# Moving the expert-mask rows, the scan's row of ones and the output-bias rows of the FFN from the vector engine to GpSimd in the last batch

A Trainium2 kernel in raw Bass, reviewed for correctness before it was run.

## The reference

~~~python
import numpy as np
import jax
import jax.numpy as jnp
def _softmax(x, axis=-1):
    return jax.nn.softmax(x, axis=axis)
def _gelu(x):
    return jax.nn.gelu(x, approximate=True)
def _silu(x):
    return jax.nn.silu(x)
def _sigmoid(x):
    return jax.nn.sigmoid(x)
def _layernorm(x, axis=-1, eps=1e-05):
    m = jnp.mean(x, axis=axis, keepdims=True)
    v = jnp.var(x, axis=axis, keepdims=True)
    return (x - m) / jnp.sqrt(v + eps)
def _scatter_add(tgt, idx, src, axis=0):
    return tgt.at[idx].add(src)
def _segment_sum(src, seg, n):
    return jax.ops.segment_sum(src, seg, n)
kernel_name = 'mk_prb_d1_jaxref_r8_5d59aa'
def setup_inputs(seed: int=0):
    np.random.seed(seed)
    _w = jnp.asarray
    def _L0_attn_setup():
        import jax, jax.numpy as jnp
        import numpy as np
        B, L, E, H, WINDOW = (4, 128, 128, 16, 4)
        D = E // H
        SCALING = D ** (-0.5)
        def _get_relative_embeddings(emb, length):
            pad_length = max(length - (WINDOW + 1), 0)
            if pad_length > 0:
                emb = jnp.pad(emb, ((0, 0), (pad_length, pad_length), (0, 0)))
            start = max(WINDOW + 1 - length, 0)
            return emb[:, start:start + 2 * length - 1]
        def _rel_to_abs(x):
            bh, length, _ = x.shape
            x = jnp.pad(x, ((0, 0), (0, 0), (0, 1)))
            xf = x.reshape(bh, length * 2 * length)
            xf = jnp.pad(xf, ((0, 0), (0, length - 1)))
            xfin = xf.reshape(bh, length + 1, 2 * length - 1)
            return xfin[:, :length, length - 1:]
        def _abs_to_rel(x):
            bh, length, _ = x.shape
            x = jnp.pad(x, ((0, 0), (0, 0), (0, length - 1)))
            xf = x.reshape(bh, length * (2 * length - 1))
            xf = jnp.pad(xf, ((0, 0), (length, 0)))
            xfin = xf.reshape(bh, length, 2 * length)
            return xfin[:, :, 1:]
        key = jax.random.key(seed)
        ks = jax.random.split(key, 12)
        s = E ** (-0.5)
        return {'hidden_states': jax.random.normal(ks[0], (B, L, E), dtype=jnp.float32), 'Wq': jax.random.normal(ks[1], (E, E), dtype=jnp.float32) * s, 'bq': jnp.zeros((E,), dtype=jnp.float32), 'Wk': jax.random.normal(ks[2], (E, E), dtype=jnp.float32) * s, 'bk': jnp.zeros((E,), dtype=jnp.float32), 'Wv': jax.random.normal(ks[3], (E, E), dtype=jnp.float32) * s, 'bv': jnp.zeros((E,), dtype=jnp.float32), 'Wo': jax.random.normal(ks[4], (E, E), dtype=jnp.float32) * s, 'bo': jnp.zeros((E,), dtype=jnp.float32), 'emb_rel_k': jax.random.normal(ks[5], (1, 2 * WINDOW + 1, D), dtype=jnp.float32) * SCALING, 'emb_rel_v': jax.random.normal(ks[6], (1, 2 * WINDOW + 1, D), dtype=jnp.float32) * SCALING}
    _L0_attn_in = _L0_attn_setup()
    def _L0_ffn_setup():
        import jax, jax.numpy as jnp
        import numpy as np
        TOPK = 2
        CAPACITY_FACTOR = 1.0
        EPS = 1e-06
        B, S, D = (4, 512, 128)
        E = 8
        SUB_H = 256 // E
        key = jax.random.key(seed)
        ks = jax.random.split(key, 7)
        x = jax.random.normal(ks[0], (B, S, D), dtype=jnp.float32)
        w_gate_w = jax.random.normal(ks[1], (D, E), dtype=jnp.float32) * 0.02
        w_gate_b = jnp.zeros((E,), jnp.float32)
        W1 = jax.random.normal(ks[2], (E, D, SUB_H), dtype=jnp.float32) * 0.02
        b1 = jnp.zeros((E, SUB_H), jnp.float32)
        W2 = jax.random.normal(ks[3], (E, SUB_H, D), dtype=jnp.float32) * 0.02
        b2 = jnp.zeros((E, D), jnp.float32)
        return {'x': x, 'w_gate_w': w_gate_w, 'w_gate_b': w_gate_b, 'W1': W1, 'b1': b1, 'W2': W2, 'b2': b2}
    _L0_ffn_in = _L0_ffn_setup()
    _d = {'L0_attn_hidden_states': _L0_attn_in['hidden_states'], 'L0_attn_Wq': _L0_attn_in['Wq'], 'L0_attn_bq': _L0_attn_in['bq'], 'L0_attn_Wk': _L0_attn_in['Wk'], 'L0_attn_bk': _L0_attn_in['bk'], 'L0_attn_Wv': _L0_attn_in['Wv'], 'L0_attn_bv': _L0_attn_in['bv'], 'L0_attn_Wo': _L0_attn_in['Wo'], 'L0_attn_bo': _L0_attn_in['bo'], 'L0_attn_emb_rel_k': _L0_attn_in['emb_rel_k'], 'L0_attn_emb_rel_v': _L0_attn_in['emb_rel_v'], 'L0_ffn_w_gate_w': _L0_ffn_in['w_gate_w'], 'L0_ffn_w_gate_b': _L0_ffn_in['w_gate_b'], 'L0_ffn_W1': _L0_ffn_in['W1'], 'L0_ffn_b1': _L0_ffn_in['b1'], 'L0_ffn_W2': _L0_ffn_in['W2'], 'L0_ffn_b2': _L0_ffn_in['b2']}
    _x0 = _d['L0_attn_hidden_states']
    _d['L0_attn_hidden_states'] = jax.random.normal(jax.random.fold_in(jax.random.key(seed), 1), (8, 512, 128), dtype=_x0.dtype)
    del _x0
    return _d
def reference(L0_attn_hidden_states, L0_attn_Wq, L0_attn_bq, L0_attn_Wk, L0_attn_bk, L0_attn_Wv, L0_attn_bv, L0_attn_Wo, L0_attn_bo, L0_attn_emb_rel_k, L0_attn_emb_rel_v, L0_ffn_w_gate_w, L0_ffn_w_gate_b, L0_ffn_W1, L0_ffn_b1, L0_ffn_W2, L0_ffn_b2):
    def _L0_attn_ref(hidden_states, Wq, bq, Wk, bk, Wv, bv, Wo, bo, emb_rel_k, emb_rel_v):
        import jax, jax.numpy as jnp
        import numpy as np
        B, L, E, H, WINDOW = (4, 128, 128, 16, 4)
        D = E // H
        SCALING = D ** (-0.5)
        def _get_relative_embeddings(emb, length):
            pad_length = max(length - (WINDOW + 1), 0)
            if pad_length > 0:
                emb = jnp.pad(emb, ((0, 0), (pad_length, pad_length), (0, 0)))
            start = max(WINDOW + 1 - length, 0)
            return emb[:, start:start + 2 * length - 1]
        def _rel_to_abs(x):
            bh, length, _ = x.shape
            x = jnp.pad(x, ((0, 0), (0, 0), (0, 1)))
            xf = x.reshape(bh, length * 2 * length)
            xf = jnp.pad(xf, ((0, 0), (0, length - 1)))
            xfin = xf.reshape(bh, length + 1, 2 * length - 1)
            return xfin[:, :length, length - 1:]
        def _abs_to_rel(x):
            bh, length, _ = x.shape
            x = jnp.pad(x, ((0, 0), (0, 0), (0, length - 1)))
            xf = x.reshape(bh, length * (2 * length - 1))
            xf = jnp.pad(xf, ((0, 0), (length, 0)))
            xfin = xf.reshape(bh, length, 2 * length)
            return xfin[:, :, 1:]
        bsz, tgt_len, _ = hidden_states.shape
        def shape(t):
            return t.reshape(bsz, tgt_len, H, D).transpose(0, 2, 1, 3).reshape(bsz * H, tgt_len, D)
        q = shape((hidden_states @ Wq + bq) * SCALING)
        k = shape(hidden_states @ Wk + bk)
        v = shape(hidden_states @ Wv + bv)
        src_len = k.shape[1]
        attn_weights = jnp.einsum('btd,bsd->bts', q, k)
        rel_k = _get_relative_embeddings(emb_rel_k, src_len)
        rel_logits = jnp.einsum('btd,md->btm', q, rel_k[0])
        attn_weights = attn_weights + _rel_to_abs(rel_logits)
        attn_probs = jax.nn.softmax(attn_weights, axis=-1)
        attn_output = jnp.einsum('bts,bsd->btd', attn_probs, v)
        rel_v = _get_relative_embeddings(emb_rel_v, src_len)
        rel_weights = _abs_to_rel(attn_probs)
        attn_output = attn_output + jnp.einsum('btm,md->btd', rel_weights, rel_v[0])
        out = attn_output.reshape(bsz, H, tgt_len, D).transpose(0, 2, 1, 3).reshape(bsz, tgt_len, E)
        return out @ Wo + bo
    def _L0_ffn_ref(x, w_gate_w, w_gate_b, W1, b1, W2, b2):
        import jax, jax.numpy as jnp
        import numpy as np
        TOPK = 2
        CAPACITY_FACTOR = 1.0
        EPS = 1e-06
        B, S, D = (4, 512, 128)
        E = 8
        SUB_H = 256 // E
        Bx, Sx, Dx = x.shape
        Ex = w_gate_b.shape[0]
        K = Sx // 2
        capacity = int(CAPACITY_FACTOR * Bx)
        gate_scores = jax.nn.softmax(x @ w_gate_w + w_gate_b, axis=-1)
        _, top_idx = jax.lax.top_k(gate_scores, TOPK)
        mask = jax.nn.one_hot(top_idx, Ex, dtype=gate_scores.dtype).sum(axis=-2)
        masked = gate_scores * mask
        denom = masked.sum(axis=0, keepdims=True) + EPS
        route = masked / denom * capacity
        route_eb = jnp.transpose(route, (2, 0, 1))
        _, seq_ids = jax.lax.top_k(route_eb, K)
        seq_ids = jnp.sort(seq_ids, axis=-1)
        xg = jax.vmap(lambda idx: jnp.take_along_axis(x, idx[..., None], axis=1))(seq_ids)
        h = jnp.einsum('ebkd,edh->ebkh', xg, W1) + b1[:, None, None, :]
        h = jax.nn.gelu(h, approximate=False)
        o = jnp.einsum('ebkh,ehd->ebkd', h, W2) + b2[:, None, None, :]
        flat_ids = (jnp.arange(Bx)[None, :, None] * Sx + seq_ids).reshape(-1)
        outs = jnp.zeros((Bx * Sx, Dx), x.dtype).at[flat_ids].add(o.reshape(-1, Dx))
        return outs.reshape(Bx, Sx, Dx)
    x = L0_attn_hidden_states
    xn = _layernorm(x, axis=-1)
    x = x + _L0_attn_ref(xn, L0_attn_Wq, L0_attn_bq, L0_attn_Wk, L0_attn_bk, L0_attn_Wv, L0_attn_bv, L0_attn_Wo, L0_attn_bo, L0_attn_emb_rel_k, L0_attn_emb_rel_v) + _L0_ffn_ref(xn, L0_ffn_w_gate_w, L0_ffn_w_gate_b, L0_ffn_W1, L0_ffn_b1, L0_ffn_W2, L0_ffn_b2)
    return x
_drawn_inputs = setup_inputs
def setup_inputs(seed=0):
    import zlib
    import numpy as np
    out = dict(_drawn_inputs(seed))
    spreads = {'L0_attn_bq': (0.0, 0.799),
     'L0_attn_bk': (0.0, 2.0),
     'L0_attn_bv': (0.0, 0.1),
     'L0_attn_bo': (0.0, 0.1),
     'L0_ffn_w_gate_b': (0.0, 0.1),
     'L0_ffn_b1': (0.0, 0.705),
     'L0_ffn_b2': (0.0, 0.1)}
    factors = {'L0_attn_emb_rel_k': 8.0, 'L0_attn_emb_rel_v': 8.0, 'L0_ffn_W1': 3.023}
    for name, (base, spread) in spreads.items():
        noise = np.random.default_rng([zlib.crc32(name.encode()), seed]).standard_normal(out[name].shape)
        drawn = base * np.exp(spread * noise) if base else spread * noise
        out[name] = jnp.asarray(drawn.astype(out[name].dtype))
    for name, factor in factors.items():
        out[name] = (out[name] * factor).astype(out[name].dtype)
    return out
~~~

## The kernel before

This version passed the check below.

Parts that the change does not touch are left out, as marked.

~~~python
import numpy as np
import concourse.bass as bass
from concourse import mybir
from contextlib import ExitStack
fp32 = mybir.dt.float32
bf16 = mybir.dt.bfloat16
int32 = mybir.dt.int32
ALU = mybir.AluOpType
ACT = mybir.ActivationFunctionType
AX = mybir.AxisListType
B, T, E, H = 8, 512, 128, 16
D = E // H
WINDOW = 4
J = 2 * WINDOW + 1
P = 128
TB = T // P
NEXP = 8
HID = 32
TOPK = 2
KEEP = T // 2
CAPACITY = float(B)
GATE_EPS = 1e-6
LN_EPS = 1e-5
SCALING = D ** -0.5
QUADS = 4
G = H // QUADS
UNITS = G * TB
NPROJ = 3 * E + NEXP
JH = J * H
PARTS = 3
QK_ROWS = PARTS * PARTS * D
C_ROW = QK_ROWS
BAND = P + 2 * WINDOW
NEG = -1e30
VW = 32
SEARCH_BITS = 31
TWO_ONES = 0x3F803F80
LATE = 4
FIRST_COLUMNS = (("ident", P), ("wcat", NPROJ), ("bqk", 2))
REST_COLUMNS = (("band", BAND), ("edge", 2 * JH), ("headmask", H), ("ek", J), ("ev", J * D),
                ("wo", E), ("earlier", NEXP * NEXP), ("batchmask", B), ("w1", NEXP * HID), ("b1", 2), ("w2", 2 * E), ("b2", E))
def build_program(nc, x_in, first_in, rest_in, brow_in, out):
    ctx = ExitStack()
    with ctx:
        def sb(name, shape, dt=fp32):
            return ctx.enter_context(nc.sbuf_tensor(name, shape, dt))
        def sem(name):
            return ctx.enter_context(nc.semaphore(name))
        def dram(name, shape, dt=fp32):
            return nc.dram_tensor(name, shape, dt, kind="Internal").ap()
# ... lines 51 to 98 left out
        Q = sb("Q", [P, QUADS, G, T], bf16)
        K = sb("K", [P, QUADS, G, T], bf16)
# ... lines 101 to 117 left out
        PT = sb("PT", [P, TB, G, T])
# ... lines 119 to 124 left out
        s_bank = [ctx.enter_context(nc.psum_tensor(f"s_bank{i}", [P, T], fp32)) for i in range(2)]
        st_bank = [ctx.enter_context(nc.psum_tensor(f"st_bank{i}", [P, T], fp32)) for i in range(2)]
        pv_bank = ctx.enter_context(nc.psum_tensor("pv_bank", [P, T], fp32))
        m0 = ctx.enter_context(nc.psum_tensor("m0", [P, T], fp32))
        m1 = ctx.enter_context(nc.psum_tensor("m1", [P, T], fp32))
        m2 = ctx.enter_context(nc.psum_tensor("m2", [P, T], fp32))
# ... lines 131 to 140 left out
        SROW = B * NEXP
        srow = gtmp[0:SROW, B * NEXP * HID // 2:]
        equal = srow[:, 0:T]
        ones_t = srow[:, T:2 * T]
        order = srow[:, 2 * T:3 * T]
        picked = srow[:, 3 * T:4 * T]
        g_den = sb("g_den", [P, TB, NEXP])
        route = sb("route", [P, TB, SROW])
        route_rows = sb("route_rows", [SROW, T])
        above = sb("above", [SROW, T], bf16)
        small = sb("small", [SROW, 8])
        cand = sb("cand", [SROW, 1], int32)
        drop = sb("drop", [SROW, 1], int32)
        sel = sb("sel", [P, T], bf16)
        sel_m1 = sb("sel_m1", [P, T], bf16)
        names = ("x0_in x_rest_in first_in rest_in brow_in pads_written zero_pad_ready rows_set scaled masks_ready block_ready setup_pool bias_ready "
                 "stats0_ready stats_ready eps0_ready eps_ready pow0_ready pow_ready "
                 "xn_ready xnT_ps xnT_ready xnT_saved xnT_back xnT_back_first pv_clear nat_ps nat_ready qkT_ps qkT_ready split_ready parts_saved kv_saved "
                 "v_near_in qk_prod_ready near_qk_ready rel_ps rel_ready near_ready gates_ready vaug_ready "
                 "st_ps exp_ready s_ps max_ready pv_ps pvT_ready o_ps o_raw_ready c_ready cT_ps cT_ready "
                 "near_c_ready near_p_ready near_v_ready near_den_ready "
                 "o_ready oT_ps oT_ready wo_ps x_res_ready dve_step pool_step "
                 "g_shift_ready g_exp_ready route_ready route_ps route_kept sel_ready b2_rows_ready h_ps g_ready y_ps ffn_ready out_even out_odd").split()
        S = {n: sem(n) for n in names}
        packed = [sem(f"packed{q}") for q in range(QUADS)]
        c_rows_in = [sem(f"c_rows_in{q}") for q in range(QUADS)]
        k_near_in = [sem(f"k_near_in{half}") for half in range(2)]
        PACK_DMAS = 2 + PARTS
        block = ctx.enter_context(nc.Block())
        def wait(eng, s, value):
            if isinstance(value, int) and value <= 0:
                return
            eng.wait_ge(s, value)
        class Steps:
            def __init__(self, eng, s):
                self.eng, self.s, self.n = eng, s, 0
            def did(self, ins):
                ins.then_inc(self.s, 1)
                self.n = self.n + 1
            def settle(self):
                self.eng.wait_ge(self.s, self.n)
        def at(b):
            return slice(b, b + 1) if isinstance(b, int) else bass.ds(b, 1)
        def span(start, size):
# ... lines 185 to 190 left out
        def _(sp):
            def load(dst, src, s):
                sp.dma_start(dst, src).then_inc(S[s], 16)
            xv = x_in.rearrange("b (n p) e -> b p n e", p=P)
            load(x_all[:, 0, :, :], xv[0], "x0_in")
# ... lines 196 to 203 left out
            def after(b, n=1):
                return (b[0], b[1] + n)
            def part(tensor, b, start=0, size=None):
                names = " ".join("abcdef"[:len(tensor.shape)])
                per = int(np.prod(tensor.shape[1:]))
# ... lines 209 to 214 left out
            def save_xnT(b):
                sp_wait(S["xnT_ready"], line(b, 1, 1))
                sp.dma_start(part(xnT_dram, b).rearrange("(p t) -> p t", t=T), xnT[:, :]).then_inc(S["xnT_saved"], 16)
            def save_kv(b):
                sp_wait(S["nat_ready"], line(b, TB, TB))
                for rows, c in ((k_rows, E), (v_rows, 2 * E)):
                    dst = part(rows, b, WINDOW * E, T * E).rearrange("(n p e) -> p n e", p=P, e=E)
                    sp.dma_start(dst, nat[:, :, c:c + E]).then_inc(S["kv_saved"], 16)
            def windows(rows, b, blocks=slice(0, TB)):
                v = part(rows, b, 0, T * E).rearrange("(n p e) -> p n e", p=P, e=E)[:, blocks, :]
# ... lines 225 to 235 left out
            def save_parts(b):
                for n, (dst, src) in enumerate(((q_parts_dram, q_parts), (k_parts_dram, k_parts))):
                    sp_wait(S["split_ready"], line(b, 2, n + 1))
                    for i in range(PARTS):
                        d = part(dst, b, i * E * T, E * T).rearrange("(d h t) -> h d t", h=H, t=T)
                        sp.dma_start(d, src[:, i, :]).then_inc(S["parts_saved"], 16)
            def pack(b, q, free):
                sp_wait(S["st_ps"], free)
                sp.dma_start(Q[C_ROW:C_ROW + 2, q, :, :].rearrange("p g t -> p (g t)"), zero_rows[:, :]).then_inc(packed[q], 16)
                sp_wait(S["parts_saved"], line(b, 16 * 2 * PARTS, 16 * 2 * PARTS))
                size, row = G * T, H * T
                src = part(q_parts_dram, b, q * size, size)
                src = bass.AP(tensor=src.tensor, offset=src.offset, ap=[[0, PARTS], [row, PARTS * D], [1, size]])
                dst = Q[0:QK_ROWS, q, :, :].rearrange("p g t -> p (g t)")
                sp.dma_start(dst, src).then_inc(packed[q], 16)
                for i in range(PARTS):
                    src = part(k_parts_dram, b, i * E * T + q * size, size)
                    src = bass.AP(tensor=src.tensor, offset=src.offset, ap=[[0, PARTS], [row, D], [1, size]])
                    dst = K[i * PARTS * D:(i + 1) * PARTS * D, q, :, :].rearrange("p g t -> p (g t)")
                    sp.dma_start(dst, src).then_inc(packed[q], 16)
            zero = (0, 0)
            save_kv(zero)
# ... lines 258 to 267 left out
            load_v_near(zero)
            def body(b, first, last):
                units = QUADS * UNITS
                nxt = after(b)
# ... lines 272 to 281 left out
                if last:
                    sp_wait(S["xnT_saved"], 16 * B)
                    for q in range(QUADS):
                        sp_wait(S["st_ps"], line(b, units, UNITS * (q + 1)))
                        sp.dma_start(xnT_all[:, 2 * q:2 * q + 2, :],
                                     xnT_dram[2 * q:2 * q + 2].rearrange("b p t -> p b t"))\
                            .then_inc(S["xnT_back"] if q else S["xnT_back_first"], 16)
            body((0, 0), True, False)
            with sp.Fori(0, B - 2) as i:
# ... lines 291 to 293 left out
            with sp.Fori(0, B // 2) as i:
                for half, s in enumerate(("out_even", "out_odd")):
                    sp_wait(S["ffn_ready"], 2 * i + half + 1)
                    dst = ov[at(2 * i + half), :, :, :].rearrange("o p n e -> p (o n) e")
                    sp.dma_start(dst, ffn_out[:, half, :].rearrange("p (n e) -> p n e", e=E)).then_inc(S[s], 16)
            sp_wait(S["out_even"], 16 * B // 2)
            sp_wait(S["out_odd"], 16 * B // 2)
        @block.tensor
        def _(pe):
            def transposes_xn(b):
                pe.wait_ge(S["xn_ready"], TB * (b + 1))
                for n in range(TB):
                    ins = pe.transpose(m1[:, n * P:(n + 1) * P], xn[:, n, :], ident[:, :])
                ins.then_inc(S["xnT_ps"], 1)
            def project(b, n):
                bank = (m1, m2)[n % 2]
# ... lines 310 to 319 left out
            def relative(b, n):
# ... lines 321 to 328 left out
                if at_edge:
                    ins = pe.matmul(bank[:, 0:JH], ident[:, :], edge[:, n // (TB - 1), :], start=False, stop=True)
                ins.then_inc(S["rel_ps"], 1)
            def s_unit(b, q, u):
                if u == 0:
# ... lines 334 to 342 left out
            def st_unit(b, q, u):
# ... lines 344 to 351 left out
                pe.matmul(bank[:, cols], ident_b[:, :], band_b[:, mask], start=False, stop=True,
                          skip_group_check=True).then_inc(S["st_ps"], 1)
            def pv(b, q, n):
                pe.wait_ge(S["exp_ready"], QUADS * UNITS * b + UNITS * q + G * (n + 1))
                if n == 0:
                    pe.wait_ge(S["vaug_ready"], QUADS * b + q + 1)
# ... lines 358 to 360 left out
                for g in range(G):
                    ins = pe.matmul(pv_bank[VW * g:VW * g + D + 1, :], vaug[:, q, n, g, :], PT[:, n, g, :],
                                    start=(n == 0), stop=(n == TB - 1))
                ins.then_inc(S["pv_ps"], 1)
            def transpose_o(b, q):
                pe.wait_ge(S["pvT_ready"], QUADS * b + q + 1)
# ... lines 367 to 370 left out
                for n in range(TB):
                    ins = pe.transpose(m0[:, n * P:(n + 1) * P], pvT[:, n * P:(n + 1) * P], ident[:, :])
                ins.then_inc(S["o_ps"], 1)
            def transpose_c(b, q):
                pe.wait_ge(S["c_ready"], QUADS * b + q + 1)
# ... lines 376 to 378 left out
            def transpose_attn(b, bank_free):
                bank_free()
                pe.wait_ge(S["o_ready"], b + 1)
                for n in range(TB):
                    ins = pe.transpose(m1[:, n * P:(n + 1) * P], o_nat[:, n, :], ident[:, :])
                ins.then_inc(S["oT_ps"], 1)
            def project_out(b, bank_free):
                bank_free()
                pe.wait_ge(S["oT_ready"], b + 1)
                for n in range(TB):
                    cols = slice(n * P, (n + 1) * P)
                    pe.matmul(m2[:, cols], oT[:, cols], wo[:, :], start=True, stop=False)
                    ins = pe.matmul(m2[:, cols], ones_rows[:, :], brow_parts[:, NPROJ:NPROJ + E], start=False, stop=True)
                ins.then_inc(S["wo_ps"], 1)
            pe.wait_ge(S["first_in"], 16)
            transposes_xn(0)
# ... lines 395 to 473 left out
            def ffn_sums(i):
                for half in range(2):
# ... lines 476 to 479 left out
                    for n in range(TB):
# ... lines 481 to 484 left out
                        for k in range(PARTS):
                            ins = pe.matmul(y_bank[half][:, cols], sel[:, cols],
                                            b2_rows[:, at(2 * i + half), k, :].rearrange("p o e -> p (o e)"),
                                            start=False, stop=(k == PARTS - 1))
                    ins.then_inc(S["y_ps"], 1)
            pe.wait_ge(S["xnT_back_first"], 16)
            pe.wait_ge(S["sel_ready"], 1)
            ffn_hidden(0)
            pe.wait_ge(S["pvT_ready"], QUADS * B)
            pe.wait_ge(S["o_raw_ready"], QUADS * B - 1)
            for n in range(TB):
                ins = pe.transpose(m0[:, n * P:(n + 1) * P], pvT[:, n * P:(n + 1) * P], ident[:, :])
            ins.then_inc(S["o_ps"], 1)
            pe.wait_ge(S["o_raw_ready"], QUADS * B)
            ffn_sums(0)
            transpose_attn(B - 1, lambda: pe.wait_ge(S["oT_ready"], B - 1))
            project_out(B - 1, lambda: pe.wait_ge(S["x_res_ready"], B - 1))
            pe.wait_ge(S["xnT_back"], 16 * (QUADS - 1))
            with pe.Fori(1, B // 2) as i:
# ... lines 504 to 506 left out
        def _(act):
# ... lines 508 to 527 left out
            def copy_qkT(b, n):
                act.wait_ge(S["qkT_ps"], 2 * b + n + 1)
                wait(act, S["split_ready"], 2 * b - 1 + n)
                wait(act, S["parts_saved"], 16 * 2 * PARTS * b)
                act.activation((q_parts, k_parts)[n][:, 0, :], (m1, m2)[n][:, :], ACT.Identity, bias=bqk[:, n:n + 1])
            def keep_qkT(b, n):
# ... lines 534 to 540 left out
            def exp_unit(b, q, u):
                done = QUADS * UNITS * b + UNITS * q + u
                act.wait_ge(S["st_ps"], done + 1)
                n, g = u // G, u % G
                if g == 0:
# ... lines 546 to 551 left out
            def copy_c(b, q):
# ... lines 553 to 555 left out
                elif not (isinstance(b, int) and b == 0):
                    act.wait_ge(c_rows_in[QUADS - 1], 16 * b)
                act.activation(cT[:, :], m0_b[0:2 * UNITS, 0:P], ACT.Copy).then_inc(S["cT_ready"], 1)
                act.wait_ge(S["cT_ready"], QUADS * b + q + 1)
                act.dma_start(Q[C_ROW:C_ROW + 2, q, :, :], cT[:, :]).then_inc(c_rows_in[q], 16)
            def gates_exp(b):
                act.wait_ge(S["g_shift_ready"], b + 1)
                act.activation(g_exp[:, :, :], g_exp[:, :, :], ACT.Exp).then_inc(S["g_exp_ready"], 1)
            def near_exp(b):
                act.wait_ge(S["near_c_ready"], b + 1)
# ... lines 566 to 588 left out
            act.wait_ge(S["stats_ready"], 1)
            def body(b, last):
                first = isinstance(b, int) and b == 0
                for q in range(QUADS):
# ... lines 593 to 630 left out
            def ffn(i):
                for half in range(2):
                    for c in range(2):
                        act.wait_ge(S["h_ps"], 4 * i + 2 * half + c + 1)
                        wait(act, S["y_ps"], 2 * i + half - 1)
                        bank = (st_bank[0], st_bank[1], s_bank[0], s_bank[1])[2 * half + c]
                        act.activation(g_hid[:, half, c, :], bank[:, :], ACT.Gelu, bias=b1[:, c:c + 1])\
                            .then_inc(S["g_ready"], 1)
            ffn(0)
            copy_oT(B - 1)
# ... lines 641 to 643 left out
        def _(pool):
            own = Steps(pool, S["pool_step"])
            def split(b, n):
                src, parts = ((qT, q_parts), (kT, k_parts))[n]
                pool.wait_ge(S["qkT_ready"], 2 * b + n + 1)
# ... lines 649 to 651 left out
                own.settle()
                pool.tensor_tensor(parts[:, 2, :], rest1[:, :], parts[:, 1, :], ALU.subtract).then_inc(S["split_ready"], 1)
            def near_products(b, n):
                pool.wait_ge(k_near_in[n // 2], 16 * (b + 1))
# ... lines 656 to 664 left out
            def fill_vaug(b, q):
# ... lines 666 to 669 left out
                for n in range(TB):
                    ins = pool.tensor_tensor(vaug[:, q, n, :, 0:D], nat[:, n, c:c + G * D].rearrange("p (g d) -> p g d", d=D),
                                             one, ALU.mult)
                ins.then_inc(S["vaug_ready"], 1)
            def near_values(b, n):
                pool.wait_ge(S["near_p_ready"], b + 1)
# ... lines 676 to 683 left out
                for half in (4, 2, 1):
                    own.did(pool.tensor_tensor(pv_prod[:, 0:half, :], pv_prod[:, 0:half, :], pv_prod[:, half:2 * half, :], ALU.add))
                    own.settle()
                pool.tensor_tensor(near_v[:, n, :], pv_prod[:, 0, :], pv_prod[:, J - 1, :], ALU.add).then_inc(S["near_v_ready"], 1)
            def add_emb_v(b):
                pool.wait_ge(S["rest_in"], 16)
# ... lines 690 to 709 left out
                c = slice(first_batch * TB, end * TB)
                pool.tensor_tensor(rstd[:, c], var_eps[:, c], minus_half[:, c], ALU.pow).then_inc(S["pow_ready"], 1)
            inverse_deviations(1, LATE, 1)
            for n in range(TB):
                near_products(0, n)
            for q in range(QUADS):
                fill_vaug(0, q)
            def body(b, last):
                first = isinstance(b, int) and b == 0
                if not first:
                    fill_vaug(b, QUADS - 1)
                add_emb_v(b)
                if not last:
                    for n in range(2):
                        split(b + 1, n)
                    for n in range(TB):
                        near_products(b + 1, n)
                    if first:
                        inverse_deviations(LATE, B, 2)
                    for q in range(2):
                        fill_vaug(b + 1, q)
                for n in range(TB):
                    near_values(b, n)
                if not last:
                    fill_vaug(b + 1, 2)
            body(0, False)
            steps = TB + 2 * 2 + TB * (4 + 1)
            start = own.n
            with pool.Fori(1, B - 1) as b:
                own.n = (b - 1) * steps + start
                body(b, False)
            own.n = start + (B - 2) * steps
            body(B - 1, True)
        @block.vector
        def _(dve):
            own = Steps(dve, S["dve_step"])
            def three_parts(dst, src, rest, part):
                own.did(dve.tensor_copy(dst(0), src))
                own.settle()
                own.did(dve.tensor_tensor(rest, src, dst(0), ALU.subtract))
                own.settle()
                own.did(dve.tensor_copy(dst(1), rest))
                own.settle()
                own.did(dve.tensor_tensor(dst(2), rest, dst(1), ALU.subtract))
                own.settle()
            def sum_near_qk(b, n):
                dve.wait_ge(S["qk_prod_ready"], TB * b + n + 1)
                if n == 0:
                    wait(dve, S["near_ready"], b)
                dve.tensor_reduce(near_qk[:, n, :], qk_prod[:, n % 2, :].rearrange("p (m d) -> p m d", d=D)[:, :, 0:D // 2],
                                  AX.X, ALU.add)\
                    .then_inc(S["near_qk_ready"], 1)
            def near_logits(b):
                own.settle()
                dve.wait_ge(S["near_qk_ready"], TB * (b + 1))
                dve.wait_ge(S["rel_ready"], TB * (b + 1))
                wait(dve, S["near_c_ready"], b)
                dve.tensor_tensor(near[:, :, :, :].rearrange("p n j h -> p n (j h)"), near_qk[:, :, :], rel[:, :, :], ALU.add)\
                    .then_inc(S["near_ready"], 1)
            def near_maxima(b):
                dve.wait_ge(S["near_ready"], b + 1)
                own.did(dve.tensor_reduce(neg_near[:, :, :], near[:, :, :, :].rearrange("p n j h -> p n h j"), AX.X, ALU.max,
                                          negate=True))
            def max_unit(b, q, u):
                dve.wait_ge(S["s_ps"], QUADS * UNITS * b + UNITS * q + u + 1)
                dve.tensor_reduce(neg_max[:, q % 2, u // TB, u % TB:u % TB + 1], s_bank[u % 2][:, :], AX.X, ALU.max, negate=True)\
                    .then_inc(S["max_ready"], 1)
            def row_maximum(b, q, step):
                hs = slice(q * G, q * G + G)
                own.settle()
                if step == 0:
                    dve.wait_ge(S["max_ready"], QUADS * UNITS * b + UNITS * (q + 1))
                    own.did(dve.tensor_tensor(neg_c[:, :, :], neg_max[:, q % 2, :, :], neg_near[:, :, hs].rearrange("p n g -> p g n"),
                                              ALU.min))
# ... lines 784 to 793 left out
            def near_minus_max(b):
                own.settle()
                c_rep = c_used[:, :, :].rearrange("p n (o h) -> p n o h", o=1).to_broadcast([P, TB, J, H])
                wait(dve, S["near_p_ready"], b)
                dve.tensor_tensor(near_p[:, :, :, :], near[:, :, :, :], c_rep, ALU.add).then_inc(S["near_c_ready"], 1)
            def near_sums(b):
                dve.wait_ge(S["near_p_ready"], b + 1)
                dve.tensor_reduce(near_den[:, :, :], near_p[:, :, :, :].rearrange("p n j h -> p n h j"), AX.X, ALU.add)\
                    .then_inc(S["near_den_ready"], 1)
            def gates_shift(b):
# ... lines 804 to 807 left out
                gm = g_max[:, :].rearrange("p (n o) -> p n o", o=1).to_broadcast([P, TB, NEXP])
                dve.tensor_tensor(g_exp[:, :, :], gl, gm, ALU.subtract).then_inc(S["g_shift_ready"], 1)
            def gate_pairs(b):
                other = nat[:, :, 3 * E:NPROJ].rearrange("p n (o f) -> p n o f", o=1).to_broadcast([P, TB, NEXP, NEXP])
# ... lines 812 to 829 left out
            def gates_sum(b):
                dve.wait_ge(S["g_exp_ready"], b + 1)
                own.did(dve.tensor_reduce(g_sum[:, :], g_exp[:, :, :], AX.X, ALU.add))
                own.settle()
# ... lines 834 to 841 left out
            def keep_o(b, q):
                dve.wait_ge(S["o_ps"], QUADS * b + q + 1)
                src = m0[:, :].rearrange("p (n g c) -> p n g c", n=TB, c=VW)
                dve.tensor_copy(o_raw[:, :, q * G:(q + 1) * G, :], src[:, :, :, 0:D + 1]).then_inc(S["o_raw_ready"], 1)
            def finish_attention(b, step):
                own.settle()
# ... lines 848 to 863 left out
            def add_residual(b):
                dve.wait_ge(S["wo_ps"], b + 1)
                xb = x_all[:, at(b), :, :].rearrange("p o n e -> p (o n e)")
                dve.tensor_tensor(xb, m2[:, :], xb, ALU.add).then_inc(S["x_res_ready"], 1)
            def block_stats(c):
                own.did(dve.bn_stats(stats[:, c, :], x_all[:, c // TB, c % TB, :]))
# ... lines 870 to 881 left out
            def add_eps(cols, s):
                own.settle()
                dve.tensor_scalar(var_eps[:, cols], mean_var[:, cols, 1], LN_EPS, None, ALU.add).then_inc(S[s], 1)
            def shifts(cols, pow_ready, ready, count=1):
                dve.wait_ge(S[pow_ready], count)
                dve.scalar_tensor_tensor(shift[:, cols], mean_var[:, cols, 0], -1.0, rstd[:, cols], ALU.mult, ALU.mult)\
                    .then_inc(S[ready], 1)
            dve.wait_ge(S["x0_in"], 16)
            batch_stats(0)
            gather_stats(0, 1)
            add_eps(slice(0, TB), "eps0_ready")
            dve.memset(brow_parts[:, :], 0.0).then_inc(S["dve_step"], 1)
            dve.memset(ones_rows[:, :], 1.0).then_inc(S["dve_step"], 1)
            own.n += 2
            dve.wait_ge(S["first_in"], 16)
            dve.tensor_scalar(wcat[:, 0:E], wcat[:, 0:E], SCALING, None, ALU.mult).then_inc(S["scaled"], 1)
            dve.tensor_scalar(bqk[:, 0:1], bqk[:, 0:1], SCALING, None, ALU.mult).then_inc(S["scaled"], 1)
            shifts(slice(0, TB), "pow0_ready", "stats0_ready")
            dve.wait_ge(S["brow_in"], 16)
            own.did(dve.tensor_scalar(brow[:, 0:E], brow[:, 0:E], SCALING, None, ALU.mult))
            own.settle()
            br = gtmp[0:PARTS, 1024:1024 + NPROJ + E]
            bparts = qk_prod[0:PARTS, :, :].rearrange("p a n -> p (a n)")[:, 0:3 * (NPROJ + E) // 2 + 2].bitcast(bf16)
            NB = NPROJ + E
            three_parts(lambda i: bparts[:, i * NB:(i + 1) * NB], brow, br, None)
            own.did(dve.tensor_scalar(brow_parts[0:PARTS, :], bparts[:, 0:NB], ident[0:PARTS, 0:1], None, ALU.mult))
            for i in (1, 2):
                own.settle()
                ins = dve.scalar_tensor_tensor(brow_parts[0:PARTS, :], bparts[:, i * NB:(i + 1) * NB], ident[0:PARTS, i:i + 1],
                                               brow_parts[0:PARTS, :], ALU.mult, ALU.add)
                if i == 1:
                    own.did(ins)
            ins.then_inc(S["bias_ready"], 1)
            dve.tensor_copy(ident_b[:, :], ident[:, :]).then_inc(S["masks_ready"], 1)
            dve.wait_ge(S["rest_in"], 16)
            dve.tensor_copy(band_b[:, :], band_f[:, :]).then_inc(S["masks_ready"], 1)
            ek_rep = ek[:, :].rearrange("p (j o) -> p j o", o=1).to_broadcast([P, J, H])
            hm_rep = headmask[:, :].rearrange("p (o h) -> p o h", o=1).to_broadcast([P, J, H])
            dve.tensor_tensor(ek_block[:, :, :], ek_rep, hm_rep, ALU.mult).then_inc(S["block_ready"], 1)
            dve.wait_ge(S["x_rest_in"], 16)
            start = own.n
            with dve.Fori(1, LATE) as b:
                own.n = (b - 1) * TB + start
                batch_stats(b)
            own.n = start + (LATE - 1) * TB
            gather_stats(1, LATE)
            add_eps(slice(TB, LATE * TB), "eps_ready")
            for n, (src, parts) in enumerate(((qT, q_parts), (kT, k_parts))):
# ... lines 930 to 933 left out
                own.settle()
                dve.tensor_tensor(parts[:, 2, :], rest1[:, :], parts[:, 1, :], ALU.subtract).then_inc(S["split_ready"], 1)
                dve.wait_ge(S["split_ready"], n + 1)
            shifts(slice(TB, LATE * TB), "pow_ready", "stats_ready")
# ... lines 938 to 944 left out
            for step in range(4):
                row_maximum(0, 0, step)
            gate_steps = (gates_shift, gates_equal, gates_above, gates_earlier, gates_before, gates_count, gates_sum, gates_score)
            for u in range(UNITS):
                max_unit(0, 1, u)
                if u < len(gate_steps):
                    gate_steps[u](0)
            def during_first_batch(q, u):
                blocks = (B - LATE) * TB
                if q * UNITS + u < blocks:
                    block_stats(LATE * TB + q * UNITS + u)
                if (q, u) == (1, 1):
                    gather_stats(LATE, B)
                    add_eps(slice(LATE * TB, B * TB), "eps_ready")
                if (q, u) == (3, 8):
                    shifts(slice(LATE * TB, B * TB), "pow_ready", "stats_ready", 2)
                if (q, u) == (3, 10):
                    own.did(dve.memset(sel[:, :], 0.0))
                if (q, u) == (3, 11):
                    own.did(dve.memset(sel_m1[:, :], 0.0))
                if (q, u) == (3, 12):
                    three_parts(lambda i: b2_parts[:, i, :], b2[:, :], b2_rest[:, :], None)
            def selection():
                own.settle()
                own.did(dve.tensor_reduce(g_den[:, :, :], scores[:, :, :, :].rearrange("p n b e -> p n e b"), AX.X, ALU.add))
                yield
                own.settle()
                own.did(dve.tensor_scalar(g_den[:, :, :], g_den[:, :, :], GATE_EPS, None, ALU.add))
                yield
                own.settle()
                own.did(dve.reciprocal(g_den[:, :, :], g_den[:, :, :]))
                yield
                own.settle()
                own.did(dve.tensor_scalar(g_den[:, :, :], g_den[:, :, :], CAPACITY, None, ALU.mult))
                yield
                own.settle()
                gd = g_den[:, :, :].rearrange("p n (o e) -> p n o e", o=1).to_broadcast([P, TB, B, NEXP])
                dve.tensor_tensor(route[:, :, :].rearrange("p n (b e) -> p n b e", e=NEXP), scores[:, :, :, :], gd, ALU.mult).then_inc(S["route_ready"], 1)
                yield
                dve.wait_ge(S["route_ps"], 1)
                dve.tensor_copy(route_rows[:, :], m1[0:SROW, :]).then_inc(S["route_kept"], 1)
                dve.wait_ge(S["route_kept"], 1)
                own.did(dve.memset(cand[:, :], 1 << (SEARCH_BITS - 1)))
                own.settle()
                value = cand[:, :].bitcast(fp32)
                for bit in range(SEARCH_BITS - 1, -1, -1):
                    own.did(dve.tensor_scalar(above[:, :], route_rows[:, :], value, None, ALU.is_ge, ALU.add, accum_out=small[:, 2:3]))
                    yield
                    own.settle()
                    own.did(dve.tensor_scalar(drop[:, :], small[:, 2:3], float(KEEP), float(1 << bit), ALU.is_lt, ALU.mult))
                    yield
                    own.settle()
                    own.did(dve.scalar_tensor_tensor(cand[:, :], cand[:, :], (1 << bit) >> 1, drop[:, :],
                                                     ALU.bitwise_xor, ALU.bitwise_xor))
                    yield
                    own.settle()
                dve.wait_ge(S["qk_prod_ready"], TB * B)
                own.did(dve.memset(ones_t, 1.0))
                own.did(dve.tensor_scalar(above[:, :], route_rows[:, :], value, None, ALU.is_gt, ALU.add, accum_out=small[:, 2:3]))
                own.did(dve.tensor_scalar(equal, route_rows[:, :], value, None, ALU.is_equal))
                own.settle()
                own.did(dve.tensor_tensor_scan(order, ones_t, equal, 0.0, ALU.mult, ALU.add))
                own.did(dve.tensor_scalar(small[:, 3:4], small[:, 2:3], -1.0, float(KEEP), ALU.mult, ALU.add))
                own.settle()
                own.did(dve.scalar_tensor_tensor(picked, order, small[:, 3:4], equal, ALU.is_le, ALU.mult))
                own.settle()
                own.did(dve.tensor_tensor(sel[0:SROW, :], picked, above[:, :], ALU.add))
                own.settle()
                own.did(dve.tensor_scalar(sel_m1[0:SROW, :], sel[0:SROW, :], -1.0, None, ALU.add))
                yield
                own.settle()
                rep = ident[:, 0:B * NEXP].rearrange("p (n o) -> p n o", o=1).to_broadcast([P, B * NEXP, HID])
                dve.tensor_scalar(expert_rows, rep, -NEG, None, ALU.mult).then_inc(S["sel_ready"], 1)
                yield
                dve.wait_ge(S["st_ps"], QUADS * UNITS * (B - 1) + 2 * UNITS)
                for i in range(PARTS):
                    part = b2_parts[:, i, :].rearrange("p (o e) -> p o e", o=1).to_broadcast([P, B, E])
                    mask = batchmask[:, :].rearrange("p (b o) -> p b o", o=1).to_broadcast([P, B, E])
                    dve.tensor_tensor(b2_rows[:, :, i, :], part, mask, ALU.mult).then_inc(S["b2_rows_ready"], 1)
                    yield
            FINISH_AT = ((0, 10), (0, 11), (1, 3))
            NEAR_QK_AT = ((1, 10), (1, 12), (2, 6), (2, 8))
            GATE_STEPS_AT = ((0, 13), (0, 14), (0, 15), (1, 4), (1, 5), (1, 6), (1, 7), (1, 8))
            def body(b, last, select=None):
                first = isinstance(b, int) and b == 0
                for q in range(QUADS):
                    due = (b, q + 1) if q < QUADS - 1 else (b + 1, 0)
                    if q < QUADS - 1 or not last:
                        row_maximum(*due, 0)
                    for u in range(UNITS):
                        if q < 2:
                            max_unit(b, q + 2, u)
                        elif not last:
                            max_unit(b + 1, q - 2, u)
                        if u < 3 and (q < QUADS - 1 or not last):
                            row_maximum(*due, u + 1)
                        if u == 9:
                            if q > 0:
                                keep_o(b, q - 1)
                            elif not first:
                                keep_o(b - 1, QUADS - 1)
# ... lines 1046 to 1087 left out
            def ffn(i):
                for half, s in enumerate(("out_even", "out_odd")):
                    wait(dve, S[s], 16 * i)
                    dve.wait_ge(S["y_ps"], 2 * i + half + 1)
                    xb = x_all[:, at(2 * i + half), :, :].rearrange("p o n e -> p (o n e)")
                    dve.tensor_tensor(ffn_out[:, half, :], (pv_bank, m0)[half][:, :], xb, ALU.add).then_inc(S["ffn_ready"], 1)
            ffn(0)
            add_residual(B - 1)
            with dve.Fori(1, B // 2) as i:
                ffn(i)
def kernel(**inputs):
# ... lines 1099 to 1103 left out
    arrays = {
        "x": a["hidden_states"],
        "brow": np.tile(np.concatenate([a["bq"], a["bk"], a["bv"], a["w_gate_b"], a["bo"]])[None], (PARTS, 1)),
    }
    blocks = {
# ... lines 1109 to 1111 left out
        "ek": np.tile(a["emb_rel_k"][0].T, (H, 1)),
        "ev": np.tile(a["emb_rel_v"].reshape(1, J * D), (P, 1)),
# ... lines 1114 to 1116 left out
        "b2": np.tile(a["b2"], (P // NEXP, 1)),
# ... lines 1118 to 1125 left out
    blocks |= {
# ... lines 1127 to 1130 left out
        "earlier": np.tile((np.arange(NEXP)[None, :] < np.arange(NEXP)[:, None]).astype(f).reshape(1, -1), (P, 1)),
# ... lines 1132 to 1138 left out
    args = [nc.dram_tensor(n, v.shape, mybir.dt.from_np(v.dtype), kind="ExternalInput").ap() for n, v in arrays.items()]
    out = nc.dram_tensor("out_0", (B, T, E), fp32, kind="ExternalOutput").ap()
# ... lines 1141 to 1144 left out
~~~

## The change

In the last batch the vector engine carries both the attention maxima and the expert selection, while GpSimd has spare time. The change has GpSimd write `expert_rows`, `ones_t` and `b2_rows`, none of which depends on the selection result. Two new semaphores, `expert_rows_ready` and `b2_parts_ready`, carry the hand-offs between the two engines. `sel_ready` is now raised directly by the instruction that writes `sel_m1`.

~~~diff
--- before.py
+++ after.py
@@ -159,9 +159,9 @@
                  "v_near_in qk_prod_ready near_qk_ready rel_ps rel_ready near_ready gates_ready vaug_ready "
                  "st_ps exp_ready s_ps max_ready pv_ps pvT_ready o_ps o_raw_ready c_ready cT_ps cT_ready "
                  "near_c_ready near_p_ready near_v_ready near_den_ready "
                  "o_ready oT_ps oT_ready wo_ps x_res_ready dve_step pool_step "
-                 "g_shift_ready g_exp_ready route_ready route_ps route_kept sel_ready b2_rows_ready h_ps g_ready y_ps ffn_ready out_even out_odd").split()
+                 "g_shift_ready g_exp_ready route_ready route_ps route_kept sel_ready expert_rows_ready b2_parts_ready b2_rows_ready h_ps g_ready y_ps ffn_ready out_even out_odd").split()
         S = {n: sem(n) for n in names}
         packed = [sem(f"packed{q}") for q in range(QUADS)]
         c_rows_in = [sem(f"c_rows_in{q}") for q in range(QUADS)]
         k_near_in = [sem(f"k_near_in{half}") for half in range(2)]
@@ -727,10 +727,22 @@
                     if first:
                         inverse_deviations(LATE, B, 2)
                     for q in range(2):
                         fill_vaug(b + 1, q)
+                if last:
+                    own.settle()
+                    rep = ident[:, 0:B * NEXP].rearrange("p (n o) -> p n o", o=1).to_broadcast([P, B * NEXP, HID])
+                    pool.tensor_scalar(expert_rows, rep, -NEG, 0.0, ALU.mult, ALU.add).then_inc(S["expert_rows_ready"], 1)
+                    pool.memset(ones_t, 1.0).then_inc(S["expert_rows_ready"], 1)
                 for n in range(TB):
                     near_values(b, n)
+                if last:
+                    pool.wait_ge(S["st_ps"], QUADS * UNITS * b + 2 * UNITS)
+                    pool.wait_ge(S["b2_parts_ready"], 1)
+                    for i in range(PARTS):
+                        part = b2_parts[:, i, :].rearrange("p (o e) -> p o e", o=1).to_broadcast([P, B, E])
+                        mask = batchmask[:, :].rearrange("p (b o) -> p b o", o=1).to_broadcast([P, B, E])
+                        pool.tensor_tensor(b2_rows[:, :, i, :], part, mask, ALU.mult).then_inc(S["b2_rows_ready"], 1)
                 if not last:
                     fill_vaug(b + 1, 2)
             body(0, False)
             steps = TB + 2 * 2 + TB * (4 + 1)
@@ -742,17 +754,21 @@
             body(B - 1, True)
         @block.vector
         def _(dve):
             own = Steps(dve, S["dve_step"])
-            def three_parts(dst, src, rest, part):
+            def three_parts(dst, src, rest, ready=None):
                 own.did(dve.tensor_copy(dst(0), src))
                 own.settle()
                 own.did(dve.tensor_tensor(rest, src, dst(0), ALU.subtract))
                 own.settle()
                 own.did(dve.tensor_copy(dst(1), rest))
                 own.settle()
-                own.did(dve.tensor_tensor(dst(2), rest, dst(1), ALU.subtract))
-                own.settle()
+                ins = dve.tensor_tensor(dst(2), rest, dst(1), ALU.subtract)
+                if ready is not None:
+                    ins.then_inc(ready, 1)
+                else:
+                    own.did(ins)
+                    own.settle()
             def sum_near_qk(b, n):
                 dve.wait_ge(S["qk_prod_ready"], TB * b + n + 1)
                 if n == 0:
                     wait(dve, S["near_ready"], b)
@@ -902,9 +918,9 @@
             own.settle()
             br = gtmp[0:PARTS, 1024:1024 + NPROJ + E]
             bparts = qk_prod[0:PARTS, :, :].rearrange("p a n -> p (a n)")[:, 0:3 * (NPROJ + E) // 2 + 2].bitcast(bf16)
             NB = NPROJ + E
-            three_parts(lambda i: bparts[:, i * NB:(i + 1) * NB], brow, br, None)
+            three_parts(lambda i: bparts[:, i * NB:(i + 1) * NB], brow, br)
             own.did(dve.tensor_scalar(brow_parts[0:PARTS, :], bparts[:, 0:NB], ident[0:PARTS, 0:1], None, ALU.mult))
             for i in (1, 2):
                 own.settle()
                 ins = dve.scalar_tensor_tensor(brow_parts[0:PARTS, :], bparts[:, i * NB:(i + 1) * NB], ident[0:PARTS, i:i + 1],
@@ -962,9 +978,9 @@
                     own.did(dve.memset(sel[:, :], 0.0))
                 if (q, u) == (3, 11):
                     own.did(dve.memset(sel_m1[:, :], 0.0))
                 if (q, u) == (3, 12):
-                    three_parts(lambda i: b2_parts[:, i, :], b2[:, :], b2_rest[:, :], None)
+                    three_parts(lambda i: b2_parts[:, i, :], b2[:, :], b2_rest[:, :], S["b2_parts_ready"])
             def selection():
                 own.settle()
                 own.did(dve.tensor_reduce(g_den[:, :, :], scores[:, :, :, :].rearrange("p n b e -> p n e b"), AX.X, ALU.add))
                 yield
@@ -998,9 +1014,9 @@
                                                      ALU.bitwise_xor, ALU.bitwise_xor))
                     yield
                     own.settle()
                 dve.wait_ge(S["qk_prod_ready"], TB * B)
-                own.did(dve.memset(ones_t, 1.0))
+                dve.wait_ge(S["expert_rows_ready"], 2)
                 own.did(dve.tensor_scalar(above[:, :], route_rows[:, :], value, None, ALU.is_gt, ALU.add, accum_out=small[:, 2:3]))
                 own.did(dve.tensor_scalar(equal, route_rows[:, :], value, None, ALU.is_equal))
                 own.settle()
                 own.did(dve.tensor_tensor_scan(order, ones_t, equal, 0.0, ALU.mult, ALU.add))
@@ -1009,20 +1025,9 @@
                 own.did(dve.scalar_tensor_tensor(picked, order, small[:, 3:4], equal, ALU.is_le, ALU.mult))
                 own.settle()
                 own.did(dve.tensor_tensor(sel[0:SROW, :], picked, above[:, :], ALU.add))
                 own.settle()
-                own.did(dve.tensor_scalar(sel_m1[0:SROW, :], sel[0:SROW, :], -1.0, None, ALU.add))
-                yield
-                own.settle()
-                rep = ident[:, 0:B * NEXP].rearrange("p (n o) -> p n o", o=1).to_broadcast([P, B * NEXP, HID])
-                dve.tensor_scalar(expert_rows, rep, -NEG, None, ALU.mult).then_inc(S["sel_ready"], 1)
-                yield
-                dve.wait_ge(S["st_ps"], QUADS * UNITS * (B - 1) + 2 * UNITS)
-                for i in range(PARTS):
-                    part = b2_parts[:, i, :].rearrange("p (o e) -> p o e", o=1).to_broadcast([P, B, E])
-                    mask = batchmask[:, :].rearrange("p (b o) -> p b o", o=1).to_broadcast([P, B, E])
-                    dve.tensor_tensor(b2_rows[:, :, i, :], part, mask, ALU.mult).then_inc(S["b2_rows_ready"], 1)
-                    yield
+                dve.tensor_scalar(sel_m1[0:SROW, :], sel[0:SROW, :], -1.0, None, ALU.add).then_inc(S["sel_ready"], 1)
             FINISH_AT = ((0, 10), (0, 11), (1, 3))
             NEAR_QK_AT = ((1, 10), (1, 12), (2, 6), (2, 8))
             GATE_STEPS_AT = ((0, 13), (0, 14), (0, 15), (1, 4), (1, 5), (1, 6), (1, 7), (1, 8))
             def body(b, last, select=None):
~~~

## The check

The check is the build for the chip, then a run in the instruction-level simulator with its race detector on. The run must end, and the outputs must be finite and agree with the reference within bounds. The ways it can end:

A. it passes
B. a data race: two accesses to the same memory (SBUF, PSUM or DRAM) that nothing orders, a PSUM bank conflict among them
C. a semaphore race: a wait that different increments can meet, or an increment or clear that is not ordered with a wait and can change what the wait sees
D. deadlock or hang: instructions wait on each other for ever, whether the build finds the cycle, the simulator stops, or the run times out
E. NaN or inf turns up in an output or on the way
F. wrong values: finite, but they differ from the reference by more than the check allows
G. a read of memory that was never written or still holds another tile's data, or an access out of bounds
H. the build refuses the kernel: no space, an operand or instruction that the hardware rules do not allow, or a check of the builder such as low-precision accumulation
I. the chip stops the program with an error

## The review, before the run

**Scratch `gtmp` (`expert_rows`, `ones_t`).** This deserves the least trust, because the declaration of `gtmp` is not shown and GpSimd now writes it much earlier than the vector engine did.
- `srow` starts at column 8·8·32/2 = 1024. `expert_rows` therefore fits below it as 2048 bf16, and `ones_t` is columns 1536 to 2047 on 64 partitions. The two writes are disjoint, and `equal`, `order` and `picked` lie elsewhere.
- The old `dve.wait_ge(S["qk_prod_ready"], TB * B)` hints that `gtmp` shares bytes with something `near_products` uses. GpSimd runs `near_products(B-1, ...)` in the previous body, and `own.settle()` covers its counted steps.
- If the bytes are also read by `sum_near_qk(B-1, n)` or the gate steps of batch B-1, those run on the vector engine during batch B-2, at (2,8) and (1,8) at the latest. The prologue does gates for batch 0, so a body handles b+1.
- Before the new writes GpSimd runs `fill_vaug(B-1, 3)`. To reuse `vaug[:, 3]` it must wait for the P·V product of quad 3 of batch B-2.
- That product follows `c_ready` of that quad, raised in q = 2 after the gate steps. It should also follow the score units of batch B-1 that need `max_ready` from q = 3, after `near_logits` waited on `near_qk_ready`. An order exists in either case, though the `fill_vaug` wait is in hidden lines.
- `pv_prod` cannot overlap `gtmp`. The old version had no `near_v_ready` wait there and would have raced.

**`expert_rows_ready`.** There are exactly two increments, from the `tensor_scalar` and the `memset`, and the wait is for 2. The vector engine waits before the scan reads `ones_t`. The PE gets `expert_rows` transitively, through that wait and then `sel_ready`.

**`sel_ready`.** There is one increment, on the `sel_m1` write. `sel` is settled just before it, so `ffn_hidden` sees `sel`, `sel_m1` and `expert_rows` complete.

**`b2_parts`.** In `three_parts`, parts 0 and 1 are settled before the last instruction, which raises `b2_parts_ready`. GpSimd waits for 1. Leaving that instruction out of `own.did` also leaves `own.n` alone, so counted waits stay consistent. The other visible call keeps `did` and `settle`.

**`b2_rows`.** GpSimd waits `QUADS * UNITS * b + 2 * UNITS` = 64·7 + 32 = 480. That is the same threshold the vector engine used, so the reuse of memory read by quads 0 and 1 is guarded as before. PARTS = 3 increments of `b2_rows_ready` remain.

**Inputs to GpSimd.** `batchmask` is covered by `pool.wait_ge(S["rest_in"], 16)` in `add_emb_v`. `ident` is covered transitively, since the PE waited on `first_in` long before.

**Deadlock.** GpSimd needs only the P·V of batch B-2 and the near values of batch B-1 before raising `expert_rows_ready`. Neither depends on the end of the selection. `keep_o(b - 1, QUADS - 1)` at (0,9) already needs that P·V, and the selection has 98 yields to get through. `near_values(B-1)` needs `near_p_ready`, which comes from row maxima. The PE's `ffn_sums` waits on GpSimd, but GpSimd waits on nothing the PE does after that.

**Step counts.** New GpSimd instructions do not use `own.did`, and they run only for `last`. `steps` = 28 for the dynamic loop still holds.

**Generator.** It now has five fewer yields. The driver is hidden; with 64 units and about 100 yields it must already tolerate exhaustion or drain the rest.

**Legality and numerics.** GpSimd touches SBUF only and already does mixed fp32/bf16 arithmetic. Shapes match the old instructions. 1e30·ident + 0 and part·mask give the same bf16 values as before. Two more semaphores bring the kernel's total to 88, under the 256 on the core, of which some are reserved.

Chances: A 78%, B 10%, C 2%, D 3%, E 1%, F 3%, G 1%, H 2%, I 0%.

Forecast: A

## The result

The version passed the check.

## Which parts matter

Each of these was run through the same check:

- the change without its part at lines 731 to 733 (from `for n in range(TB):`) of the kernel before: deadlocked ("DeadlockException: Deadlock detected! / simulate(): machine quiescent with 43 timeline(s) still parked — deadlock: /   core 0 I-2847: parked on DeviceAcquire { device: Engine { engine: PE, component: WAIT_STAGE }, role: OTHER, parts: DeviceParts { mask: 65535, mode: 0 } }")
- the change without its part at lines 1002 to 1024 (from `own.did(dve.memset(ones_t, 1.0))`) of the kernel before: failed with a data race ("RaceCondition: Single-core race (core 0) / WRITE(k_near) without proper synchronization with prior op WRITE(k_near) which is Pool instruction #425, but this WRITE is only synchronized with Pool instructions through #414. / Prior Instruction I-4440 :  PL Memset out=[dt.float32@k_near_set+1536:[[4608, 64], [1, 512]]] mode=Const constant=1065353216  update:S[expert_rows_ready]++1")

## Why

**The scratch that GpSimd now writes early.** `srow` starts at column 1024 of `gtmp`, and `ones_t = srow[:, T:2 * T]` is columns 1536 to 2047 on 64 partitions. The race message of the second partial run prints that write as `k_near_set+1536:[[4608, 64], [1, 512]]` under the name `k_near`. So `gtmp` lies over the buffer of the near keys, starting at its first column. This explains why the old code waited on `qk_prod_ready` before touching it.

The new writes come from the engine that runs `near_products`. In the loop body `near_products(b + 1, n)` precedes the last body, and the new block opens with `own.settle()`. The count `steps = TB + 2 * 2 + TB * (4 + 1)` fits one counted product per `near_products` call, but its body is left out. The full version passed with the race detector on, so whatever else uses those bytes is ordered too. Which hidden line does that is not settled.

**`ones_t` and `expert_rows` across engines.** GpSimd raises `expert_rows_ready` once on each of two instructions, and the vector engine waits with `dve.wait_ge(S["expert_rows_ready"], 2)` before the scan reads `ones_t`. `expert_rows` reaches the PE through this wait and then `sel_ready`, which the `sel_m1` write raises.

Both ends were tested. With the old vector lines kept, the vector engine wrote `ones_t` without a wait on `expert_rows_ready`; the nearest wait before it was the one on `qk_prod_ready`. The tool reported the write as synchronized with Pool instructions only "through #414", while the GpSimd memset is #425. It does not say which wait reached #414. Among the printed selection writes, only the vector memset of `ones_t` overlaps columns 1536 to 2047. So the old waits are not enough once GpSimd is the writer, and the new wait supplies the order for the scan's read of `ones_t`. A wait for 1 instead of 2 would leave the memset uncovered; that was not run.

**Deadlock.** In code order, the vector wait stands in `selection()`, after the bit search. The GpSimd increments stand in the last body, before its `near_values`. What precedes them there is `fill_vaug(b, QUADS - 1)` and `add_emb_v(b)`, neither of which needs the end of the selection.

With the GpSimd part left out, nothing raises `expert_rows_ready` or `b2_rows_ready`, and the machine went quiescent with 43 timelines parked. The tool names the PE's wait stage but not the semaphore. By the code, the vector engine stops at the wait for 2, so `sel_ready` never rises and the PE cannot pass its wait for it.

**`b2_rows`.** The new block waits `QUADS * UNITS * b + 2 * UNITS`, which is 64·7 + 32 = 480, the threshold the vector engine used. It stands after `near_values`. `b2_parts_ready` is raised by the last instruction of `three_parts`. Parts 0 and 1 were settled before that instruction, so one increment covers all three. `PARTS` = 3 increments of `b2_rows_ready` remain. No run tests this hand-off alone.

**Counts.** None of the new GpSimd instructions calls `own.did`, and they run only under `if last`, outside the `Fori` loop. In `three_parts` the branch with `ready` skips `own.did`, so `own.n` matches the increments of `dve_step`. Bumping one without the other would hang or weaken every later `settle()`; that was not run.

**Numbers.** `expert_rows` is still `rep` times 1e30, with 0.0 added. `b2_rows` is the same product of the same operands.

## On a chip

The pass does not show that the move saves time on a chip. The Trainium skill's "SBUF — State Buffer" page says a vector instruction with two SBUF inputs and a GpSimd instruction that reads SBUF contend for the shared port pair, and the second to start blocks fully. No chip run or timing is shown.

## The review in hindsight

The review was right, and the deciding step was matching the two increments against the one wait: "There are exactly two increments, from the `tensor_scalar` and the `memset`, and the wait is for 2." Both partial runs show that the hand-off is needed: leaving out the GpSimd part, increments included, deadlocks, and keeping the old vector lines races. Neither run tests the count of two by itself.

It also read the old `qk_prod_ready` wait as a hint that `gtmp` shares bytes with something `near_products` uses. The race message bears this out with the name `k_near`.

One weakness is real. The argument that vector readers of batch B-1 are done leans on a chain through `fill_vaug`, the P·V product and "should also follow the score units", most of it in hidden lines. The review says so itself, yet states that "An order exists in either case".

## What to carry to other kernels

When a write moves to another engine, the old wait in front of the consumer may cover that engine only up to an earlier instruction; here the old waits reached Pool #414 and the new write was #425. Give the moved write its own increment, count the increments against the wait, and remove the old write together with adding the wait. Work out which named buffer a scratch view lies in, because the order that matters is with every user of the same bytes of that buffer.
